# A change to a kernel

A Trainium2 kernel in raw Bass. Each change is traced through the code before it is run; then its result is given, and at the end why.

## The inputs

From the reference program:

~~~python
kernel_name = 'mk_decoder_preln_d2_seqx_r8_a07fb5'
~~~

The reference program's inputs, by name, type and shape:

~~~text
x: float32 [1, 1024, 128]
ctx_768: float32 [1, 6404, 96]
L0_attn_w_q: float32 [128, 128]
L0_attn_w_k: float32 [128, 128]
L0_attn_w_v: float32 [128, 128]
L0_attn_w_o: float32 [128, 128]
L0_xattn_wq: float32 [128, 128]
L0_xattn_bq: float32 [128]
L0_xattn_wk: float32 [96, 128]
L0_xattn_bk: float32 [128]
L0_xattn_wv: float32 [96, 128]
L0_xattn_bv: float32 [128]
L0_xattn_wo: float32 [128, 128]
L0_xattn_bo: float32 [128]
L0_ffn_rw1: float32 [128, 512]
L0_ffn_rb1: float32 [512]
L0_ffn_rw2: float32 [512, 8]
L0_ffn_rb2: float32 [8]
L0_ffn_W1: float32 [8, 128, 512]
L0_ffn_b1: float32 [8, 512]
L0_ffn_W2: float32 [8, 512, 128]
L0_ffn_b2: float32 [8, 128]
L1_attn_Wq: float32 [128, 128]
L1_attn_bq: float32 [128]
L1_attn_Wdown: float32 [128, 32]
L1_attn_bdown: float32 [32]
L1_attn_Wup: float32 [32, 256]
L1_attn_bup: float32 [256]
L1_attn_Wout: float32 [128, 128]
L1_attn_bout: float32 [128]
L1_xattn_w_q: float32 [128, 1024]
L1_xattn_w_kv: float32 [96, 2048]
L1_xattn_w_out: float32 [1024, 128]
L1_xattn_b_out: float32 [128]
L1_ffn_Wg: float32 [128, 8]
L1_ffn_bg: float32 [8]
L1_ffn_W1: float32 [8, 128, 512]
L1_ffn_W2: float32 [8, 512, 128]
L1_ffn_W3: float32 [8, 128, 512]
~~~

## The kernel

This version passes the check below. Parts that the changes do not touch are left out, as marked.

~~~python
from contextlib import ExitStack
import numpy as np
import concourse.bass as bass
from concourse import mybir
from concourse.alu_op_type import AluOpType as ALU
F32, BF16, F32R = mybir.dt.float32, mybir.dt.bfloat16, mybir.dt.float32r
ACT = mybir.ActivationFunctionType
AX = mybir.AxisListType.X
P = 128
T, D = 1024, 128
TT = T // P
HALF = 512
HALVES = T // HALF
HEADS, DH = 16, D // 16
NCTX, DC = 6404, 96
KT = -(-NCTX // P)
NPAD = KT * P
LAST_ROWS = NCTX - (KT - 1) * P
EPS = 1e-5
MASKED = -1e30
GROUP = 4
GROUPS = HEADS // GROUP
PARTS = 3
PRODUCTS = ((0, 0), (0, 1), (1, 0), (1, 1), (0, 2), (2, 0))
ROWS = (0, 8, 16, 24, 40, 48)
ROW = 32
DH2 = 64
FF, FC, EXPERTS = 512, 4, 8
LATENT = 32
class Mem:
    def __init__(self, nc, stack, prefix):
        self.nc, self.stack, self.prefix, self.sems = nc, stack, prefix, []
        stack.callback(self.zero_semaphores)
    def zero_semaphores(self):
        if self.sems:
            self.nc.clear_and_free_semaphores(self.sems)
            self.nc.all_engine_barrier()
    def sb(self, name, shape, dtype=F32):
        return self.stack.enter_context(self.nc.sbuf_tensor(f"{self.prefix}_{name}", shape, dtype))
    def sem(self, name):
        self.sems.append(self.nc.alloc_semaphore(name=f"{self.prefix}_{name}"))
        return self.sems[-1]
# ... lines 43 to 51 left out
def layernorm(nc, name, x, xn, xnT, ident, PS):
    with ExitStack() as stack:
        m = Mem(nc, stack, name)
# ... lines 55 to 58 left out
        square = m.sb("square", [P, TT, D])
# ... lines 60 to 62 left out
        block = stack.enter_context(nc.Block())
        @block.vector
        def _(dve):
            step = chained(dve, chain)
            step(dve.tensor_reduce(stat[:, :], x[:, :, :], AX, ALU.add))
            step(dve.tensor_scalar(stat[:, :], stat[:, :], 1.0 / D, None, ALU.mult))
            step(dve.tensor_tensor(xn[:, :, :], x[:, :, :], stat[:, :].unsqueeze(2).to_broadcast([P, TT, D]),
                                   ALU.subtract))
            step(dve.tensor_tensor(square[:, :, :], xn[:, :, :], xn[:, :, :], ALU.mult))
            step(dve.tensor_reduce(var[:, :], square[:, :, :], AX, ALU.add))
            dve.tensor_scalar(var[:, :], var[:, :], 1.0 / D, EPS, ALU.mult, ALU.add).then_inc(var_ready, 1)
            dve.wait_ge(rstd_ready, 1)
            dve.tensor_tensor(xn[:, :, :], xn[:, :, :], rstd[:, :].unsqueeze(2).to_broadcast([P, TT, D]),
                              ALU.mult).then_inc(xn_ready, 1)
            dve.wait_ge(turned, 1)
            dve.tensor_copy(xnT[:, 0:HALF], PS[:, 0, :]).then_inc(copied, 1)
        @block.gpsimd
        def _(pool):
            pool.memset(power[:, :], -0.5).then_inc(power_set, 1)
            pool.wait_ge(power_set, 1)
            pool.wait_ge(var_ready, 1)
            pool.tensor_tensor(rstd[:, :], var[:, :], power[:, :], ALU.pow).then_inc(rstd_ready, 1)
        @block.tensor
        def _(pe):
            pe.wait_ge(xn_ready, 1)
            for t in range(TT):
                i = pe.transpose(PS[:, t // 4, (t % 4) * P:(t % 4 + 1) * P], xn[:, t, :], ident[:, :])
                if t % 4 == 3:
                    i.then_inc(turned, 1)
        @block.scalar
# ... lines 93 to 100 stand in the diff
    fills += [("k", c, min(HALF, ntiles * P - c)) for c in range(0, ntiles * P, HALF)]
    with ExitStack() as stack:
        s = Mem(nc, stack, name)
        rest = s.sb("rest", [P, 2, HALF])
        parts = s.sb("parts", [P, RING, PARTS, HALF], BF16)
        biased = s.sb("biased", [P, 2, HALF])
        filled, biased_ok, part1, rest1 = s.sem("filled"), s.sem("biased_ok"), s.sem("part1"), s.sem("rest1")
# ... lines 108 to 114 stand in the diff
        def _(pe):
            for n, (kind, c, w) in enumerate(fills):
                if n >= 2:
                    pe.wait_ge(rest1, n - 1)
                if kind == "q":
                    i = pe.matmul(PS[:, n % 2, 0:w], wq, qsrcT[0:P, c:c + w], start=True, stop=True)
                else:
                    i = pe.matmul(PS[:, n % 2, 0:w], wk, keysT[0:krows, c:c + w], start=True, stop=True)
                i.then_inc(filled, 1)
            for t in range(ntiles):
                b = t // 4
                if t % 4 == 0 and b >= 4:
                    pe.wait_ge(v_copied, b - 3)
                i = pe.matmul(PS[:, 4 + b % 4, (t % 4) * P:(t % 4 + 1) * P], keysT[0:krows, t * P:(t + 1) * P], wv,
                              start=True, stop=True)
                if t % 4 == 3 or t == ntiles - 1:
                    i.then_inc(v_filled, 1)
        @block.scalar
        def _(act):
            def second(n):
                w = fills[n][2]
                act.wait_ge(rest1, n + 1)
                act.activation(parts[:, n % RING, 1, 0:w], rest[:, n % 2, 0:w], ACT.Copy).then_inc(part2, 1)
            for n, (kind, c, w) in enumerate(fills):
                act.wait_ge(filled, n + 1)
                if n >= RING:
                    act.wait_ge(out[n % RING], 16 * PARTS * (n // RING))
                if kind == "q":
                    if n >= 2:
                        act.wait_ge(rest1, n - 1)
                    act.activation(biased[:, n % 2, 0:w], PS[:, n % 2, 0:w], ACT.Identity,
                                   bias=bq if bq is not None else 0.0).then_inc(biased_ok, 1)
                    act.wait_ge(biased_ok, n + 1)
                source = biased if kind == "q" else PS
                act.activation(parts[:, n % RING, 0, 0:w], source[:, n % 2, 0:w], ACT.Copy).then_inc(part1, 1)
                if n >= 1:
                    second(n - 1)
            second(len(fills) - 1)
        @block.vector
        def _(dve):
# ... lines 155 to 167 left out
                    third(n - 1)
            third(len(fills) - 1)
            for b in range(vbanks):
                k = min(4, ntiles - 4 * b)
                dve.wait_ge(v_filled, b + 1)
                dve.tensor_copy(Vall[:, 4 * b:4 * b + k, :, 0:DH],
                                PS[:, 4 + b % 4, 0:k * P].rearrange("p (t h d) -> p t h d", t=k, h=HEADS)
                                ).then_inc(v_copied, 1)
        @block.gpsimd
        def _(pool):
            pool.memset(Vall[:, 0:ntiles, :, DH:DH + 1], 1.0).then_inc(ones_set, 1)
            if nkeys % P:
                pool.wait_ge(ones_set, 1)
# ... lines 181 to 191 stand in the diff
                sp.wait_ge(part3, n + 1)
                dst = qparts if kind == "q" else kparts
                for j in range(PARTS):
# ... lines 195 to 201 stand in the diff
    NCH = -(-nkeys // HALF)
    PIECE = 4
    PIECES = -(-NCH // PIECE)
    UNITS = GROUPS * HALVES
    QT = HALF // P
    RING, PV, SIDE, BANKS = 3, 4, 5, 3
    AHEAD = 4 if causal else 10
    LOADS = 16 * 2 * len(PRODUCTS)
    def keys_of(n):
        return (n % HALVES + 1) * HALF if causal else nkeys
    def tiles_of(n):
        return -(-keys_of(n) // P)
    def items_of(n):
        items = []
        for c in range(-(-keys_of(n) // HALF)):
            for a in range(2):
                for qt in range(QT):
                    end = (n % HALVES * QT + qt + 1) * P if causal else nkeys
# ... lines 220 to 222 left out
    base = [0]
    for n in range(UNITS):
        base.append(base[-1] + tiles_of(n))
    STEPS = base[UNITS]
# ... lines 227 to 232 left out
    for j in range(STEPS):
        n = unit_of[j]
        goal = ends[n + 1] + AHEAD if n + 1 < UNITS else len(maxima)
        before = ends[n] + AHEAD
        goal = before + -(-(goal - before) * (j + 1 - base[n]) // tiles_of(n))
        goal = min(len(maxima), goal)
        items = maxima[taken:goal]
        if n + 1 < UNITS and turned == n + 1 and (taken >= ends[n + 1] + 1 or j + 1 == base[n + 1]):
# ... lines 241 to 246 left out
        if n >= 1 and j == base[n] + 2:
# ... lines 248 to 253 left out
    for item in order:
# ... lines 255 to 258 left out
        elif item[0] == "o":
# ... lines 260 to 268 left out
    def cols(n):
        return slice(n % HALVES * HALF, (n % HALVES + 1) * HALF)
    PSf = PS[:, :, :].rearrange("p a b -> p (a b)")
    with ExitStack() as stack:
        m = Mem(nc, stack, name)
        prob = m.sb("prob", [P, RING, GROUP, HALF])
# ... lines 275 to 277 left out
        inv = m.sb("inv", [P, QT, GROUP])
        pieces_set, staged, row_cleared = m.sem("pieces_set"), m.sem("staged"), m.sem("row_cleared")
        first_loaded = [m.sem(f"first_loaded{i}") for i in range(PIECES)]
        k_loaded, q_loaded = [m.sem("k_loaded0"), m.sem("k_loaded1")], [m.sem("q_loaded0"), m.sem("q_loaded1")]
        max_scored, dve_freed, top_ready = m.sem("max_scored"), m.sem("dve_freed"), m.sem("top_ready")
        top_turned, negated = m.sem("top_turned"), m.sem("negated")
        scored, exped, pv_done = m.sem("scored"), m.sem("exped"), m.sem("pv_done")
        out_copied, out_turned, inverted = m.sem("out_copied"), m.sem("out_turned"), m.sem("inverted")
        block = stack.enter_context(nc.Block())
        @block.gpsimd
        def _(pool):
            for g in range(GROUPS):
                if g >= 1:
# ... lines 291 to 296 stand in the diff
                    for s in range(2):
                        r = 64 * s + ROW
                        pool.memset(Qst[r:r + 1, (g + 1) % 2, :, :], 0.0).then_inc(row_cleared, 1)
                        pool.wait_ge(row_cleared, 2 * (g - 1) + s + 1)
        @block.sync
        def _(sp):
            def load(dst, src, g, at, part_of, done):
                for i, r in enumerate(ROWS):
                    heads = src[PRODUCTS[i][part_of], g * GROUP * DH:(g + 1) * GROUP * DH, at].rearrange(
                        "(a s d) n -> s d a n", s=2, d=DH)
                    for s in range(2):
                        sp.dma_start(dst[64 * s + r:64 * s + r + DH, g % 2, :, at], heads[s]).then_inc(done, 16)
            load(Qst, qparts, 0, slice(0, T), 1, q_loaded[0])
            for i, done in enumerate(first_loaded):
                load(Kst, kparts, 0, slice(i * PIECE * HALF, min(NT * P, (i + 1) * PIECE * HALF)), 0, done)
            for g in range(1, GROUPS):
                if g >= 2:
                    sp.wait_ge(scored, 2 * base[2 * (g - 1)])
                load(Qst, qparts, g, slice(0, T), 1, q_loaded[g % 2])
                load(Kst, kparts, g, slice(0, NT * P), 0, k_loaded[g % 2])
        @block.tensor
        def _(pe):
# ... lines 319 to 322 left out
            def take(item):
                p, n = place[item], item[1]
                g = n // HALVES
                if item[0] == "m":
                    c, a, qt, w = item[2:]
                    if n % HALVES == 0 and a == 0 and qt == 0:
                        if c == 0:
# ... lines 330 to 332 left out
                            elif g >= 2:
# ... lines 334 to 337 left out
                    at = n % HALVES * HALF + qt * P
                    diagonal = causal and c * HALF + w == at + P
                    for s in range(2):
                        wait_place(p + s)
                    for s in range(2):
                        rows = slice(64 * s, 64 * s + 64)
                        i = pe.matmul(PS[:, bank(p + s), 0:w], Qst[rows, g % 2, a, at:at + P],
                                      Kst[rows, g % 2, a, c * HALF:c * HALF + w], start=True, stop=True,
                                      tile_position=(64 * s, 0))
                    if diagonal:
                        identb, by_query, _ = masks
                        for s in range(2):
                            i = pe.matmul(PS[:, bank(p + s), w - P:w], identb[:, :], by_query[:, :], start=False,
                                          stop=True, skip_group_check=True)
                    i.then_inc(max_scored, 1)
                elif item[0] == "t":
# ... lines 354 to 356 left out
                    for s in range(2):
                        r = 64 * s + ROW
                        for qt in range(QT):
                            k = (a * QT + qt) * 2 + s
                            i = pe.matmul(PS[r:r + 1, bank(p), qt * P:(qt + 1) * P], top[:, n % 2, k:k + 1],
                                          ident[:, :], start=True, stop=True, tile_position=(0, r))
                    i.then_inc(top_turned, 1)
                else:
                    wait_place(p)
                    pe.wait_ge(out_copied, n + 1)
                    for qt in range(QT):
                        i = pe.transpose(PS[:, bank(p), qt * P:(qt + 1) * P], heads_out[:, qt * P:(qt + 1) * P],
                                         ident[:, :])
                    i.then_inc(out_turned, 1)
            def score(j, a):
                n, e = unit_of[j], 2 * j + a
                g, kt = n // HALVES, j - base[n]
# ... lines 374 to 379 left out
                for s in range(2):
                    rows = slice(64 * s, 64 * s + 64)
                    i = pe.matmul(PS[:, 2 * (e % 2) + s, :], Kst[rows, g % 2, a, kt * P:(kt + 1) * P],
                                  Qst[rows, g % 2, a, cols(n)], start=True, stop=not masked, tile_position=(64 * s, 0))
                if masked:
                    identb, _, by_key = masks
# ... lines 386 to 389 left out
            def weigh(j):
# ... lines 391 to 393 left out
                if kt == 0:
                    if n >= 1:
                        pe.wait_ge(out_copied, n)
                    if n % HALVES == 0:
                        pe.wait_ge(staged, n // HALVES + 1)
# ... lines 399 to 418 left out
        def _(act):
# ... lines 420 to 426 left out
            def copy_out(n):
                act.wait_ge(pv_done, base[n + 1])
# ... lines 429 to 451 left out
        def _(dve):
# ... lines 453 to 478 left out
            dve.memset(top_piece[:, :, :, :], MASKED).then_inc(pieces_set, 1)
# ... lines 480 to 487 left out
def project_out(nc, name, PS, O, x, w, bias_row, ones_row, ident):
    with ExitStack() as stack:
        m = Mem(nc, stack, name)
        OT = m.sb("OT", [P, T])
        turned, copied, summed, added = m.sem("turned"), m.sem("copied"), m.sem("summed"), m.sem("added")
        block = stack.enter_context(nc.Block())
        @block.tensor
        def _(pe):
            for t in range(TT):
                i = pe.transpose(PS[:, t // 4, (t % 4) * P:(t % 4 + 1) * P], O[:, t, :], ident[:, :])
                if t % 4 == 3:
                    i.then_inc(turned, 1)
            pe.wait_ge(copied, 2)
            for t in range(TT):
                at = PS[:, 2 + t // 4, (t % 4) * P:(t % 4 + 1) * P]
                i = pe.matmul(at, OT[:, t * P:(t + 1) * P], w, start=True, stop=bias_row is None)
                if bias_row is not None:
                    i = pe.matmul(at, ones_row, bias_row, start=False, stop=True)
            i.then_inc(summed, 1)
        @block.scalar
        def _(act):
            for b in range(2):
                act.wait_ge(turned, b + 1)
                act.activation(OT[:, b * HALF:(b + 1) * HALF], PS[:, b, :], ACT.Copy).then_inc(copied, 1)
        @block.vector
        def _(dve):
            dve.wait_ge(summed, 1)
            dve.tensor_tensor(flat(x[:, :, :]), flat(x[:, :, :]), flat(PS[:, 2:4, :]), ALU.add).then_inc(added, 1)
def attend_over_heads(nc, name, PS, xnT, O, A, ones_row):
# ... lines 517 to 529 left out
    with ExitStack() as stack:
        m = Mem(nc, stack, name)
        wq, wdown = m.sb("wq", [P, D]), m.sb("wdown", [P, LATENT])
        wup, bq = m.sb("wup", [LATENT + 1, 2 * D]), m.sb("bq", [1, D])
# ... lines 534 to 543 left out
        loaded, one_set, lat_ready = m.sem("loaded"), m.sem("one_set"), m.sem("lat_ready")
# ... lines 545 to 548 left out
        block = stack.enter_context(nc.Block())
        @block.sync
        def _(sp):
            for dst, src in ((wq[:, :], A["mla_wq"]), (wdown[:, :], A["mla_wdown"]), (wup[:, :], A["mla_wup"]),
                             (bq[:, :], A["mla_bq"]), (bdown[:, :], A["mla_bdown"]), (trig[:, :, :, :], A["trig"])):
                sp.dma_start(dst, src).then_inc(loaded, 16)
        @block.tensor
        def _(pe):
            pe.wait_ge(loaded, 96)
            for hf in range(HALVES):
                i = pe.matmul(PS[0:LATENT, hf, :], wdown[:, :], xnT[:, hf * HALF:(hf + 1) * HALF],
                              start=True, stop=True)
            i.then_inc(lat_filled, 1)
            for t in range(TT):
                at = PS[:, 2 + t // 4, (t % 4) * P:(t % 4 + 1) * P]
                pe.matmul(at, xnT[:, t * P:(t + 1) * P], wq[:, :], start=True, stop=False)
                i = pe.matmul(at, ones_row, bq[:, :], start=False, stop=True)
            i.then_inc(filled, 1)
            pe.wait_ge(lat_ready, 1)
            pe.wait_ge(one_set, 1)
            for t in range(TT):
                i = pe.matmul(PS[:, 4 + t // 2, (t % 2) * 2 * D:(t % 2 + 1) * 2 * D], latent[:, t * P:(t + 1) * P],
                              wup[:, :], start=True, stop=True)
            i.then_inc(filled, 1)
        @block.scalar
        def _(act):
            act.wait_ge(lat_filled, 1)
            act.activation(latent[0:LATENT, :], flat(PS[0:LATENT, 0:2, :]), ACT.Identity,
                           bias=bdown[:, :]).then_inc(lat_ready, 1)
            act.wait_ge(filled, 1)
            act.activation(flat(raw_q[:, :, :]), flat(PS[:, 2:4, :]), ACT.Copy).then_inc(copied, 1)
            act.wait_ge(filled, 2)
            kv = PS[:, 4:8, :].rearrange("p b (u h c) -> p (b u) h c", u=2, h=HEADS)
            act.activation(raw_k[:, :, :, :], kv[:, :, :, 0:DH], ACT.Copy).then_inc(copied, 1)
            act.activation(v[:, :, :, :], kv[:, :, :, DH:2 * DH], ACT.Copy).then_inc(copied, 1)
            act.wait_ge(shifted, 1)
            a = att[:, :, :, :].rearrange("p t h g -> p (t h g)")
            act.activation(a, a, ACT.Exp, scale=1.0 / float(np.sqrt(DH))).then_inc(exped, 1)
        def rope(engine, step, dst, src, a, b, done):
# ... lines 588 to 595 left out
            engine.tensor_tensor(dst[:, :, :, HQ:DH], a, b, ALU.add).then_inc(done, 1)
        @block.gpsimd
        def _(pool):
            pool.memset(latent[LATENT:LATENT + 1, :], 1.0).then_inc(one_set, 1)
            pool.wait_ge(copied, 2)
            pool.wait_ge(loaded, 96)
            rope(pool, chained(pool, pchain), k, raw_k, u1[:, :, :, :], u2[:, :, :, :], k_ready)
            pool.wait_ge(k_ready, 1)
            pool.wait_ge(q_ready, 1)
            for i, n in enumerate(of_pool):
                if i >= 2:
                    pool.wait_ge(reduced, i - 1)
                if i == SCORES_OF_POOL:
                    pool.wait_ge(divided, 1)
                product(pool, n, prod[:, i % 2, :], q, k, att, v).then_inc(multiplied, 1)
        @block.vector
        def _(dve):
            step = chained(dve, chain)
            dve.wait_ge(copied, 1)
            dve.wait_ge(loaded, 96)
# ... lines 616 to 649 left out
def attend_wide_heads(nc, name, PS, ident, ctxT, xnT, x, O, A, ones_row):
# ... lines 651 to 656 left out
    QH = TT // HALVES
# ... lines 658 to 710 left out
    with ExitStack() as stack:
# ... lines 712 to 715 left out
        wk, wq, wv = m.sb("wk", [DC, 2, P]), m.sb("wq", [P, 2, P]), m.sb("wv", [DC, 2, DH2])
        wo, bo, ones_col = m.sb("wo", [P, 2, D]), m.sb("bo", [1, D]), m.sb("ones_col", [P, 1])
# ... lines 718 to 730 left out
        block = stack.enter_context(nc.Block())
        @block.gpsimd
        def _(pool):
            pool.memset(outU, 0.0).then_inc(out_copied, 1)
            pool.wait_ge(out_copied, 1)
            for n, (at, value) in enumerate((
                    (kB[DH2:P, :, :].bitcast(F32), 0.0), (qB[DH2:P, :, :].bitcast(F32), 0.0),
                    (kB[DH2:DH2 + 1, :, 0:NCTX].bitcast(F32), 1.0), (ones_col[:, :], 1.0))):
                pool.memset(at, value).then_inc(zeroed, 1)
# ... lines 740 to 747 left out
            with pool.Fori(0, PAIRS) as p:
                for u in range(2):
                    h = p * 2 + u
                    for kt in range(1, KT):
# ... lines 752 to 754 left out
                        pool.wait_ge(exped, h * KT + (kt + 3))
                        if kt == 1:
                            pool.tensor_tensor(so_far, prob[:, buffer(u, 0), :], now, ALU.add).then_inc(summed, 2)
                        else:
                            pool.wait_ge(summed, h * KT + (kt + RING))
                            pool.tensor_tensor(so_far, so_far, now, ALU.add).then_inc(summed, 1)
        @block.sync
        def _(sp):
            def load_head(head, u):
                sp.dma_start(wk[:, u, :].unsqueeze(1), A["x1_wk"][:, head, :]).then_inc(w_loaded[u], 16)
                sp.dma_start(wq[:, u, :].unsqueeze(1), A["x1_wq"][:, head, :]).then_inc(w_loaded[u], 16)
            def load_out(head, u):
                sp.dma_start(wo[:, u, :].unsqueeze(1), A["x1_wo"][:, head, :]).then_inc(wo_loaded[u], 16)
            def load_values(cols, u):
                sp.dma_start(wv[:, u, :], A["x1_wv"][:, cols]).then_inc(wv_loaded[u], 16)
            sp.dma_start(bo[:, :], A["x1_bo"]).then_inc(bo_loaded, 16)
# ... lines 771 to 784 left out
            sp.wait_ge(side_filled, side_base(HEADS - 2) + (orders[False].index(finish[-1]) + 1))
# ... lines 786 to 788 left out
        def _(pe):
            def side(item, i, v, act0, dve0, copy0, order):
# ... lines 791 to 803 left out
                if item[0] == "s":
                    for t in range(QH):
                        at = (item[1] * QH + t) * P
# ... lines 807 to 835 left out
                else:
                    for t in range(QH):
                        at = item[1] * QH + t
# ... lines 839 to 841 left out
            def head(p, u, h, last):
                v = 1 - u
                plan, order = plans[last], orders[last]
                done = [0]
# ... lines 846 to 852 left out
                def take(item):
                    if item == ("s", 0):
                        pe.wait_ge(summed, h * KT + RING)
# ... lines 856 to 859 left out
                def score(kt, hf):
                    at = PS[:, 2 * scores_set(u, kt) + hf, :]
# ... lines 862 to 865 left out
                def weigh(kt):
                    f = kt // 4
                    pe.wait_ge(exped, h * KT + (kt + 3))
# ... lines 869 to 878 left out
                for kt in range(KT):
                    items = list(plan[kt])
                    pe.wait_ge(exped, h * KT + (kt + 1))
# ... lines 882 to 911 left out
            pe.wait_ge(out_copied, HEADS + 1)
            pe.wait_ge(summed, HEADS * KT + RING)
# ... lines 914 to 920 left out
        def _(act):
            def side(item, i, h, v):
# ... lines 923 to 925 left out
                act.wait_ge(side_filled, (i + 1) if h is None else side_base(h) + (i + 1))
                if item[0] == "q":
                    cols = slice(item[1] * HALF, (item[1] + 1) * HALF)
                    act.activation(qA[:, v, cols], PS[:, bank, :], ACT.Copy).then_inc(hi_copied, 1)
                    act.activation(qB[0:DH2, v, cols], PS[0:DH2, bank, :], ACT.Copy).then_inc(hi_copied, 1)
# ... lines 931 to 934 left out
                elif item[0] == "t":
                    cols = slice(item[1] * HALF, (item[1] + 1) * HALF)
                    act.activation(qB[DH2:DH2 + 1, v, cols], PS[DH2:DH2 + 1, bank, :], ACT.Copy,
                                   scale=-1.0).then_inc(act_freed, 1)
                else:
                    f = item[1]
                    k = min(4, KT - 4 * f)
                    if h is not None:
                        used = 4 * f - 5 if item[0] == "v" else 4 * VF - 5
                        act.wait_ge(pv_done, h * KT + (used + 1 + RING))
# ... lines 945 to 947 left out
            def head(p, u, h, last):
                plan = plans[last]
                done = 0
# ... lines 951 to 975 left out
        def _(dve):
            def side(item, i, h, v, order, outputs):
# ... lines 978 to 984 left out
                if item[0] == "q":
                    cols = slice(item[1] * HALF, (item[1] + 1) * HALF)
# ... lines 987 to 1016 left out
            def head(p, u, h, last):
                plan, order = plans[last], orders[last]
                done = 0
# ... lines 1020 to 1025 left out
                dve.wait_ge(pv_done, (h + 1) * KT + RING)
# ... lines 1027 to 1043 left out
            dve.wait_ge(added, (HEADS + 1) * HALVES * (QH - 1) + 1)
            dve.wait_ge(dve_freed, dve_base(HEADS - 1) + dves(ends, len(ends)))
            dve.tensor_tensor(flat(x[:, :, :]), flat(x[:, :, :]), flat(PS[:, 0:2, :]), ALU.add).then_inc(bias_added, 1)
def experts(nc, name, PS, ident, xn, xnT, x, A, ones_row, second):
    W = 3
    with ExitStack() as stack:
# ... lines 1050 to 1073 left out
        block = stack.enter_context(nc.Block())
# ... lines 1075 to 1077 left out
        def _(sp):
            sp.dma_start(bias_g[:, :], A[name + "_bg"]).then_inc(small, 16)
            if second:
                sp.dma_start(wg[:, 0, :], A[name + "_wg"]).then_inc(small, 16)
            else:
                for dst, src in ((wg[:, :, :], "_wg"), (rw1[:, :], "_rw1"), (rb1[:, :], "_rb1"),
                                 (b2[:, :, :], "_b2")):
                    sp.dma_start(dst, A[name + src]).then_inc(small, 16)
            def load(e, u):
                sp.dma_start(w1[:, u, :].unsqueeze(1), A[name + "_w1"][:, e, :]).then_inc(w_loaded[u], 16)
                sp.dma_start(w2[:, u, :, :].unsqueeze(1), A[name + "_w2"][:, e, :, :]).then_inc(w_loaded[u], 16)
                if second:
                    sp.dma_start(w3[:, u, :].unsqueeze(1), A[name + "_w3"][:, e, :]).then_inc(w_loaded[u], 16)
                else:
                    sp.dma_start(b1[:, u, :].unsqueeze(1), A[name + "_b1"][:, e, :]).then_inc(w_loaded[u], 16)
            load(bass.ds(0, 1), 0)
            load(bass.ds(1, 1), 1)
            with sp.Fori(0, EXPERTS // 2 - 1) as i:
                for u in range(2):
                    sp.wait_ge(y_filled, i * 2 + (u + 1))
                    load(bass.ds(i * 2 + (u + 2), 1), u)
        @block.gpsimd
        def _(pool):
            for e in range(EXPERTS):
                pool.memset(order[:, :, e:e + 1], float(EXPERTS - e)).then_inc(order_set, 1)
        @block.tensor
        def _(pe):
# ... lines 1105 to 1113 left out
            for t in range(TT):
                at = PS[:, 4, t * EXPERTS:(t + 1) * EXPERTS]
                for c in range(1 if second else FC):
                    src = xnT if second else router[:, c, :]
# ... lines 1118 to 1121 left out
            with pe.Fori(0, EXPERTS // 2) as i2:
                for u in range(2):
# ... lines 1124 to 1131 left out
                    src = xsT if second else xnT
# ... lines 1133 to 1144 left out
                    for t in range(TT):
                        at = PS[:, 4 + t // 4, (t % 4) * P:(t % 4 + 1) * P]
# ... lines 1147 to 1184 left out
        def _(dve):
# ... lines 1186 to 1192 left out
            for top, hot in ((m1, hot1), (m2, hot2)):
# ... lines 1194 to 1198 left out
                if hot is hot1:
# ... lines 1200 to 1208 left out
            if second:
                step(dve.tensor_tensor(x[:, :, :], x[:, :, :], xn[:, :, :], ALU.add))
            step(dve.tensor_tensor(gates[:, :, :], hot1[:, :, :], hot2[:, :, :], ALU.add))
            dve.tensor_copy(scaled[:, 0, 0:1], gates[:, 0, 0:1]).then_inc(gated, 1)
            with dve.Fori(0, EXPERTS // 2) as i2:
                for u in range(2):
                    e = i2 * 2 + u
                    gate = gates[:, :, bass.ds(e, 1)].to_broadcast([P, TT, D])
                    if second:
                        dve.tensor_tensor(xs[:, :, :], xn[:, :, :], gate, ALU.mult).then_inc(xs_ready, 1)
# ... lines 1219 to 1232 left out
                        dve.tensor_tensor(x[:, :, :], x[:, :, :], scaled[:, :, :], ALU.add).then_inc(y_added, 1)
                        dve.wait_ge(y_added, e + 1)
def decoder(nc, A, out):
    with ExitStack() as stack:
        m = Mem(nc, stack, "k")
        PS = stack.enter_context(nc.psum_tensor("PS", [P, 8, HALF], F32))
        x, xn, xnT = m.sb("x", [P, TT, D]), m.sb("xn", [P, TT, D]), m.sb("xnT", [P, T])
        O = m.sb("O", [P, TT, D])
        ident, identb = m.sb("ident", [P, P]), m.sb("identb", [P, P], BF16)
        ones = m.sb("ones", [1, P])
        ones_row = ones[:, :]
        ctxT = m.sb("ctxT", [DC + 1, NPAD])
        kparts = nc.dram_tensor("kparts", (PARTS, P, NPAD), BF16, kind="Internal").ap()
# ... lines 1246 to 1312 stand in the diff
        with ExitStack() as s0:
            a = Mem(nc, s0, "mla")
            wout, bout = a.sb("wout", [P, D]), a.sb("bout", [1, D])
            with ExitStack() as s1:
                b = Mem(nc, s1, "start2")
                loaded = b.sem("loaded")
                block = s1.enter_context(nc.Block())
                @block.sync
                def _(sp):
                    sp.dma_start(wout[:, :], A["mla_wout"]).then_inc(loaded, 16)
                    sp.dma_start(bout[:, :], A["mla_bout"]).then_inc(loaded, 16)
                    sp.wait_ge(loaded, 32)
            attend_over_heads(nc, "mla", PS, xnT, O, A, ones_row)
            project_out(nc, "out2", PS, O, x, wout[:, :], bout[:, :], ones_row, ident)
        layernorm(nc, "norm4", x, xn, xnT, ident, PS)
        attend_wide_heads(nc, "att2", PS, ident, ctxT, xnT, x, O, A, ones_row)
        layernorm(nc, "norm5", x, xn, xnT, ident, PS)
        experts(nc, "f1", PS, ident, xn, xnT, x, A, ones_row, True)
        with ExitStack() as s1:
            b = Mem(nc, s1, "end")
            stored = b.sem("stored")
            block = s1.enter_context(nc.Block())
            @block.sync
            def _(sp):
                sp.dma_start(out.rearrange("o (t p) d -> p (o t) d", p=P), x[:, :, :]).then_inc(stored, 16)
                sp.wait_ge(stored, 16)
def layouts(i):
# ... lines 1340 to 1344 left out
    ctxT = z((DC + 1, NPAD), np.float32)
    ctxT[:DC, :NCTX] = arr("ctx_768")[0].T
    ctxT[DC, :NCTX] = 1.0
    wkv = arr("L1_xattn_w_kv")
    inner = HEADS * DH2
    def twice(w):
        w = w.reshape(w.shape[0], HEADS, DH2)
        return np.concatenate([np.concatenate([w, w], axis=2), z((w.shape[0], 1, 2 * DH2), np.float32)], axis=1)
    wo = z((2, DH2, 1 + HEADS, D), np.float32)
    wo[:, :, 1:] = arr("L1_xattn_w_out").reshape(HEADS, DH2, D).transpose(1, 0, 2)
    freq = 1.0 / 10000.0 ** (np.arange(0, DH, 2, dtype=np.float32) / DH)
    angle = (np.arange(T, dtype=np.float32)[:, None] * freq.astype(np.float32)[None, :]).astype(np.float32)
    trig = np.stack([np.cos(angle), np.sin(angle)]).astype(np.float32).reshape(2, TT, P, DH // 2).transpose(2, 0, 1, 3)
    return {
        "x": arr("x")[0], "ctxT": ctxT,
        "self_w": np.stack([arr("L0_attn_w_" + c).T for c in "qkvo"], axis=1),
        "x0_w": np.stack([arr("L0_xattn_wq"), arr("L0_xattn_wo")], axis=1),
        "x0_wkv": np.stack([np.concatenate([arr("L0_xattn_w" + c), arr("L0_xattn_b" + c)[None]]) for c in "kv"], axis=1),
        "x0_bq": arr("L0_xattn_bq")[:, None], "x0_bo": arr("L0_xattn_bo")[None],
        "f0_bg": arr("L0_ffn_rb2")[None], "f0_wg": rows(arr("L0_ffn_rw2"), FC), "f0_rw1": arr("L0_ffn_rw1"),
        "f0_rb1": arr("L0_ffn_rb1").reshape(FC, P).T, "f0_b1": arr("L0_ffn_b1").reshape(EXPERTS, FC, P).transpose(2, 0, 1),
        "f0_b2": arr("L0_ffn_b2")[None], "f0_w1": arr("L0_ffn_W1").transpose(1, 0, 2),
        "f0_w2": arr("L0_ffn_W2").reshape(EXPERTS, FC, P, D).transpose(2, 0, 1, 3),
# ... lines 1368 to 1371 left out
        "x1_wq": twice(arr("L1_xattn_w_q")), "x1_wk": twice(wkv[:, :inner]), "x1_wv": np.concatenate([wkv[:, inner:], z((DC, P - DH2), np.float32)], axis=1),
        "x1_wo": wo.reshape(2 * DH2, 1 + HEADS, D), "x1_bo": arr("L1_xattn_b_out")[None],
        "f1_bg": arr("L1_ffn_bg")[None], "f1_wg": arr("L1_ffn_Wg"), "f1_w1": arr("L1_ffn_W1").transpose(1, 0, 2),
        "f1_w3": arr("L1_ffn_W3").transpose(1, 0, 2),
        "f1_w2": arr("L1_ffn_W2").reshape(EXPERTS, FC, P, D).transpose(2, 0, 1, 3),
    }
def kernel(**inputs):
# ... lines 1379 to 1381 left out
    arrays, A = {}, {}
    for name, a in layouts(inputs).items():
        a = np.ascontiguousarray(a)
        arrays[f"in_{name}"] = a
        A[name] = nc.dram_tensor(f"in_{name}", a.shape, mybir.dt.from_np(a.dtype), kind="ExternalInput").ap()
    out = nc.dram_tensor("out_x", (1, T, D), F32, kind="ExternalOutput").ap()
    decoder(nc, A, out)
    r = run_bass_kernel_spmd(nc, [arrays], core_ids=[0])
    return r.results[0]["out_x"]
~~~

## The check

Each version is built for the chip and then run in the instruction-level simulator with its race detector on. The run must end, and the outputs must be finite and agree with the reference within bounds. A version can fail by a data race, a semaphore race, a deadlock, NaN or inf, wrong values, a read of memory that it has not written, or a refusal by the build. The simulator fills memory that was never written with NaN and refuses most reads of bytes that still belong to an earlier tile.

## Change 1, to the kernel above

~~~diff
--- before.py
+++ after.py
@@ -93,8 +93,7 @@
         def _(act):
             act.wait_ge(turned, 2)
             act.activation(xnT[:, HALF:T], PS[:, 1, :], ACT.Copy).then_inc(copied, 1)
-def project_small_heads(nc, name, m, PS, keysT, krows, nkeys, wk, wv, qsrcT, wq, bq, kparts, qparts, Vall,
-                        Kstack, Qstack, Vst):
+def project_small_heads(nc, name, m, PS, keysT, krows, nkeys, wk, wv, qsrcT, wq, bq, kparts, qparts, Vall):
     ntiles = -(-nkeys // P)
     RING = 3
     fills = [("q", f * HALF, HALF) for f in range(HALVES)]
@@ -108,7 +107,6 @@
         part2, part3 = s.sem("part2"), s.sem("part3")
         out = [s.sem(f"out{b}") for b in range(RING)]
         v_filled, v_copied, ones_set = s.sem("v_filled"), s.sem("v_copied"), s.sem("ones_set")
-        cleared = s.sem("cleared")
         vbanks = -(-ntiles // 4)
         block = stack.enter_context(nc.Block())
         @block.tensor
@@ -181,11 +179,6 @@
                 pool.memset(Vall[:, ntiles - 1, :, DH:DH + 1], 0.0).then_inc(ones_set, 1)
                 pool.wait_ge(ones_set, 2)
                 pool.memset(Vall[0:nkeys % P, ntiles - 1, :, DH:DH + 1], 1.0).then_inc(ones_set, 1)
-            for tile in (Kstack[:, :, :, :], Qstack[:, :, :, :], Vst[:, :, :, :]):
-                pool.memset(tile, 0.0).then_inc(cleared, 1)
-            pool.wait_ge(cleared, 3)
-            for s_ in range(2):
-                pool.memset(Kstack[64 * s_ + ROW:64 * s_ + ROW + 1, :, :, 0:nkeys], 1.0).then_inc(cleared, 1)
         @block.sync
         def _(sp):
             for n, (kind, c, w) in enumerate(fills):
@@ -195,7 +188,7 @@
                     sp.dma_start(dst[j, :, c:c + w], parts[:, n % RING, j, 0:w]).then_inc(out[n % RING], 16)
             for b in range(RING):
                 sp.wait_ge(out[b], 16 * PARTS * len(fills[b::RING]))
-def attend_small_heads(nc, name, PS, ident, kparts, qparts, Vall, Kst, Qst, Vst, O, nkeys, masks):
+def attend_small_heads(nc, name, PS, ident, kparts, qparts, Vall, Kst, Qst, Vst, O, nkeys, masks, spare=None):
     scale = 1.0 / float(np.sqrt(DH))
     causal = masks is not None
     NT = -(-nkeys // P)
@@ -291,6 +284,8 @@
                     pool.wait_ge(pv_done, base[2 * g])
                 pool.tensor_copy(Vst[:, :, :, 0:DH + 1],
                                  Vall[:, 0:NT, g * GROUP:(g + 1) * GROUP, :]).then_inc(staged, 1)
+                if spare is not None:
+                    spare(pool, g)
                 if 2 <= g + 1 < GROUPS:
                     pool.wait_ge(scored, 2 * base[2 * g])
                     pool.wait_ge(staged, g + 1)
@@ -1246,67 +1241,92 @@
         qparts = nc.dram_tensor("qparts", (PARTS, P, T), BF16, kind="Internal").ap()
         kparts0 = nc.dram_tensor("kparts0", (PARTS, P, T), BF16, kind="Internal").ap()
         qparts0 = nc.dram_tensor("qparts0", (PARTS, P, T), BF16, kind="Internal").ap()
-        with ExitStack() as s0:
-            a = Mem(nc, s0, "self")
-            w = a.sb("w", [P, 4, D])
-            Vall = a.sb("Vall", [P, TT, HEADS, DH + 1])
-            Kstack, Qstack = a.sb("Kstack", [P, 2, 2, T], BF16), a.sb("Qstack", [P, 2, 2, T], BF16)
-            Vst = a.sb("Vst", [P, TT, GROUP, 32])
-            by_query, by_key = a.sb("by_query", [P, P], BF16), a.sb("by_key", [P, 2 * HALF - P], BF16)
-            with ExitStack() as s1:
-                b = Mem(nc, s1, "start")
-                loaded, set_, made = b.sem("loaded"), b.sem("set"), b.sem("made")
-                block = s1.enter_context(nc.Block())
-                @block.sync
-                def _(sp):
-                    sp.dma_start(x[:, :, :], A["x"].rearrange("(t p) d -> p t d", p=P)).then_inc(loaded, 16)
-                    sp.dma_start(w[:, :, :], A["self_w"]).then_inc(loaded, 16)
-                    sp.dma_start(ctxT[:, :], A["ctxT"]).then_inc(loaded, 16)
-                    sp.wait_ge(loaded, 48)
-                @block.gpsimd
-                def _(pool):
-                    pool.memset(ident[:, :], 0.0).then_inc(set_, 1)
-                    pool.memset(identb[:, :], 0.0).then_inc(set_, 1)
-                    pool.memset(by_query[:, :], 0.0).then_inc(set_, 1)
-                    pool.memset(by_key[:, :], 0.0).then_inc(set_, 1)
-                    pool.memset(ones[:, :], 1.0).then_inc(set_, 1)
-                    pool.wait_ge(set_, 5)
-                    for t in (ident, identb):
-                        pool.affine_select(out=t[:, :], in_=t[:, :], compare_op=ALU.not_equal, fill=1.0, base=0,
-                                           pattern=[[-1, P]], channel_multiplier=1).then_inc(made, 1)
-                    pool.affine_select(out=by_query[:, :], in_=by_query[:, :], compare_op=ALU.is_ge, fill=MASKED,
-                                       base=0, pattern=[[-1, P]], channel_multiplier=1).then_inc(made, 1)
-                    pool.affine_select(out=by_key[:, :], in_=by_key[:, :], compare_op=ALU.is_ge, fill=MASKED,
-                                       base=-(HALF - P), pattern=[[1, 2 * HALF - P]],
-                                       channel_multiplier=-1).then_inc(made, 1)
-            layernorm(nc, "norm0", x, xn, xnT, ident, PS)
-            project_small_heads(nc, "proj0", a, PS, xnT, P, T, w[:, 1, :], w[:, 2, :], xnT, w[:, 0, :], None,
-                                kparts0, qparts0, Vall, Kstack, Qstack, Vst)
-            attend_small_heads(nc, "att0", PS, ident, kparts0, qparts0, Vall, Kstack, Qstack, Vst, O, T,
-                               (identb, by_query, by_key))
-            project_out(nc, "out0", PS, O, x, w[:, 3, :], None, ones_row, ident)
-        with ExitStack() as s0:
-            a = Mem(nc, s0, "cross")
-            w, wkv, bq, bo = (a.sb("w", [P, 2, D]), a.sb("wkv", [DC + 1, 2, D]), a.sb("bq", [P, 1]),
-                              a.sb("bo", [1, D]))
-            Vall = a.sb("Vall", [P, KT, HEADS, DH + 1])
-            Kstack, Qstack = a.sb("Kstack", [P, 2, 2, NPAD], BF16), a.sb("Qstack", [P, 2, 2, T], BF16)
-            Vst = a.sb("Vst", [P, KT, GROUP, 32])
-            with ExitStack() as s1:
-                b = Mem(nc, s1, "start1")
-                loaded = b.sem("loaded")
-                block = s1.enter_context(nc.Block())
-                @block.sync
-                def _(sp):
-                    for dst, src in ((w[:, :, :], "x0_w"), (wkv[:, :, :], "x0_wkv"), (bq[:, :], "x0_bq"),
-                                     (bo[:, :], "x0_bo")):
-                        sp.dma_start(dst, A[src]).then_inc(loaded, 16)
-                    sp.wait_ge(loaded, 64)
-            layernorm(nc, "norm1", x, xn, xnT, ident, PS)
-            project_small_heads(nc, "proj1", a, PS, ctxT, DC + 1, NCTX, wkv[:, 0, :], wkv[:, 1, :], xnT, w[:, 0, :],
-                                bq[:, :], kparts, qparts, Vall, Kstack, Qstack, Vst)
-            attend_small_heads(nc, "att1", PS, ident, kparts, qparts, Vall, Kstack, Qstack, Vst, O, NCTX, None)
-            project_out(nc, "out1", PS, O, x, w[:, 1, :], bo[:, :], ones_row, ident)
+        with ExitStack() as s_cross:
+            c = Mem(nc, s_cross, "cross")
+            cw, wkv, bq, bo = (c.sb("w", [P, 2, D]), c.sb("wkv", [DC + 1, 2, D]), c.sb("bq", [P, 1]),
+                               c.sb("bo", [1, D]))
+            Kcross, Qcross = c.sb("Kstack", [P, 2, 2, NPAD], BF16), c.sb("Qstack", [P, 2, 2, T], BF16)
+            Vcross = c.sb("Vst", [P, KT, GROUP, 32])
+            ctx_loaded, cross_cleared = c.sem("ctx_loaded"), c.sem("cleared")
+            def ones_rows(pool, stack_, s, keys, done):
+                r = 64 * s + ROW
+                return pool.memset(stack_[r:r + 1, :, :, 0:keys], 1.0).then_inc(done, 1)
+            def clear_cross(pool, g):
+                if g == 0:
+                    pool.memset(Kcross[:, :, :, :], 0.0).then_inc(cross_cleared, 1)
+                    pool.wait_ge(cross_cleared, 1)
+                elif g == 1:
+                    pool.memset(Qcross[:, :, :, :], 0.0).then_inc(cross_cleared, 1)
+                    pool.memset(Vcross[:, :, :, :], 0.0).then_inc(cross_cleared, 1)
+                    pool.wait_ge(cross_cleared, 3)
+                    ones_rows(pool, Kcross, 0, NCTX, cross_cleared)
+                    pool.wait_ge(cross_cleared, 4)
+                elif g == 2:
+                    ones_rows(pool, Kcross, 1, NCTX, cross_cleared)
+                    pool.wait_ge(cross_cleared, 5)
+            with ExitStack() as s0:
+                a = Mem(nc, s0, "self")
+                w = a.sb("w", [P, 4, D])
+                Vall = a.sb("Vall", [P, TT, HEADS, DH + 1])
+                Kstack, Qstack = a.sb("Kstack", [P, 2, 2, T], BF16), a.sb("Qstack", [P, 2, 2, T], BF16)
+                Vst = a.sb("Vst", [P, TT, GROUP, 32])
+                by_query, by_key = a.sb("by_query", [P, P], BF16), a.sb("by_key", [P, 2 * HALF - P], BF16)
+                with ExitStack() as s1:
+                    b = Mem(nc, s1, "start")
+                    loaded, set_, made = b.sem("loaded"), b.sem("set"), b.sem("made")
+                    block = s1.enter_context(nc.Block())
+                    @block.sync
+                    def _(sp):
+                        sp.dma_start(x[:, :, :], A["x"].rearrange("(t p) d -> p t d", p=P)).then_inc(loaded, 16)
+                        sp.dma_start(w[:, :, :], A["self_w"]).then_inc(loaded, 16)
+                        for dst, src in ((cw[:, :, :], "x0_w"), (wkv[:, :, :], "x0_wkv"), (bq[:, :], "x0_bq"),
+                                         (bo[:, :], "x0_bo")):
+                            sp.dma_start(dst, A[src]).then_inc(ctx_loaded, 16)
+                        for at in range(0, NPAD, HALF):
+                            cols = slice(at, min(NPAD, at + HALF))
+                            sp.dma_start(ctxT[:, cols], A["ctxT"][:, cols]).then_inc(ctx_loaded, 16)
+                        sp.wait_ge(loaded, 32)
+                    @block.gpsimd
+                    def _(pool):
+                        pool.memset(ident[:, :], 0.0).then_inc(set_, 1)
+                        pool.memset(identb[:, :], 0.0).then_inc(set_, 1)
+                        pool.memset(by_query[:, :], 0.0).then_inc(set_, 1)
+                        pool.memset(by_key[:, :], 0.0).then_inc(set_, 1)
+                        pool.memset(ones[:, :], 1.0).then_inc(set_, 1)
+                        pool.wait_ge(set_, 5)
+                        for t in (ident, identb):
+                            pool.affine_select(out=t[:, :], in_=t[:, :], compare_op=ALU.not_equal, fill=1.0, base=0,
+                                               pattern=[[-1, P]], channel_multiplier=1).then_inc(made, 1)
+                        pool.affine_select(out=by_query[:, :], in_=by_query[:, :], compare_op=ALU.is_ge, fill=MASKED,
+                                           base=0, pattern=[[-1, P]], channel_multiplier=1).then_inc(made, 1)
+                        pool.affine_select(out=by_key[:, :], in_=by_key[:, :], compare_op=ALU.is_ge, fill=MASKED,
+                                           base=-(HALF - P), pattern=[[1, 2 * HALF - P]],
+                                           channel_multiplier=-1).then_inc(made, 1)
+                        pool.memset(Kstack[:, :, :, :], 0.0).then_inc(set_, 1)
+                        pool.memset(Qstack[:, :, :, :], 0.0).then_inc(set_, 1)
+                        pool.memset(Vst[:, :, :, :], 0.0).then_inc(set_, 1)
+                        pool.wait_ge(set_, 8)
+                        for s in range(2):
+                            ones_rows(pool, Kstack, s, T, set_)
+                layernorm(nc, "norm0", x, xn, xnT, ident, PS)
+                project_small_heads(nc, "proj0", a, PS, xnT, P, T, w[:, 1, :], w[:, 2, :], xnT, w[:, 0, :], None,
+                                    kparts0, qparts0, Vall)
+                attend_small_heads(nc, "att0", PS, ident, kparts0, qparts0, Vall, Kstack, Qstack, Vst, O, T,
+                                   (identb, by_query, by_key), clear_cross)
+                project_out(nc, "out0", PS, O, x, w[:, 3, :], None, ones_row, ident)
+            with ExitStack() as s0:
+                a = Mem(nc, s0, "cross1")
+                Vall = a.sb("Vall", [P, KT, HEADS, DH + 1])
+                layernorm(nc, "norm1", x, xn, xnT, ident, PS)
+                with ExitStack() as s1:
+                    block = s1.enter_context(nc.Block())
+                    @block.sync
+                    def _(sp):
+                        sp.wait_ge(ctx_loaded, 16 * (4 + -(-NPAD // HALF)))
+                project_small_heads(nc, "proj1", a, PS, ctxT, DC + 1, NCTX, wkv[:, 0, :], wkv[:, 1, :], xnT,
+                                    cw[:, 0, :], bq[:, :], kparts, qparts, Vall)
+                attend_small_heads(nc, "att1", PS, ident, kparts, qparts, Vall, Kcross, Qcross, Vcross, O, NCTX, None)
+                project_out(nc, "out1", PS, O, x, cw[:, 1, :], bo[:, :], ones_row, ident)
         layernorm(nc, "norm2", x, xn, xnT, ident, PS)
         experts(nc, "f0", PS, ident, xn, xnT, x, A, ones_row, False)
         layernorm(nc, "norm3", x, xn, xnT, ident, PS)
~~~

### Trace

1. The hunks, in order.
- Hunk 1: `project_small_heads` loses the parameters `Kstack, Qstack, Vst`.
- Hunk 2: its semaphore `cleared` is removed.
- Hunk 3: its three zero memsets, `pool.wait_ge(cleared, 3)` and the two ones-row memsets on partitions 32 and 96 are removed.
- Hunk 4: `attend_small_heads` gains `spare=None`.
- Hunk 5: `spare(pool, g)` is called on GpSimd after the `Vst` copy of each group.
- Hunk 6: `cw, wkv, bq, bo, Kcross, Qcross, Vcross`, `ctx_loaded` and `cross_cleared` move to an outer scope. The start block issues the cross loads and 13 `ctxT` loads on `ctx_loaded` and waits `loaded >= 32`. It also clears the self stacks on `set_`. `clear_cross` runs inside att0. A new block waits on `ctx_loaded` before proj1. Block `start1` is removed.

2. Does the count on `ctx_loaded` match? KT = ceil(6404/128) = 51, NPAD = 6528. `range(0, 6528, 512)` gives 0, 512, ..., 6144, which is 13 loads; the last covers columns 6144:6528, 384 wide, inside both tensors. With four weight loads there are 17 DMAs, 272 in total. The wait is `16 * (4 + -(-NPAD // HALF))` = 16 × (4 + 13) = 272. The Trainium skill, "DMA: Bandwidth & Descriptors", warns that DMAs sharing a semaphore can fill each other's partial counts, and that only the full count means the data landed. 272 is the full total, reachable only when all 17 have completed.

3. Does `loaded` still match? Two DMAs, `x` and `w`, give 32, and `sp.wait_ge(loaded, 32)` asks for the full total. The removed `ctxT` increment accounts for the drop from 48.

4. Who reads the `ctx_loaded` tensors first, and is the wait ahead of it? The removed `start1` block took `sp.wait_ge(loaded, 64)` with it, and the start block no longer waits for `ctxT`. `ctxT`, `wkv`, `cw[:, 0, :]` and `bq` are first passed to proj1, `cw[:, 1, :]` and `bo` to out1. norm0, proj0, att0, out0 and norm1 receive none of them; proj0 has `keysT = xnT` and `bq = None`. The new block with the 272 wait stands directly before proj1. PE in proj1 has no wait of its own before `wq` at n = 0, so the order runs through the block's end. The Trainium skill does not say what a block's end does. The printed kernel hands data over this way throughout: `ident` is incremented on `made`, which nobody waits for, and `wout` in `start2` is covered only by a sync wait in a one-engine block, the same shape as the new one. The order is therefore 272 reached, block end, proj1.

5. Is it a fault that 17 DMAs stay in flight across block ends and semaphore clears? `zero_semaphores` clears only `self.sems` of its own `Mem`. `ctx_loaded` belongs to `c`, which is cleared when `s_cross` exits, after the 272 wait. The clears of `start`, norm0, proj0, att0, out0 and norm1 touch other semaphores, and `ctx_loaded` stays allocated, so no inner name can take its number. The destinations are allocated in `c` or `m`, outside every inner scope, so no inner tensor overlaps them during the flight. Whether a block end accepts unawaited DMAs is builder behaviour that the printed lines do not show.

6. The `set_` sequence on GpSimd. Five memsets bring it to 5, `wait_ge(set_, 5)` follows. The three new memsets come after that wait in the stream and bring 6, 7, 8. `wait_ge(set_, 8)` is the total issued so far, so only all eight meet it. The ones rows then bring 9 and 10 and overwrite partitions 32 and 96 of `Kstack`, after the zero fill has completed. Those two rows are disjoint. Neighbours: the four `affine_select` touch `ident, identb, by_query, by_key`, none of the three stacks. Increments 9 and 10 are not awaited; like those on `made`, they are followed by the block end and then the clear, since the block entered `s1` after the `Mem` callback and exits first.

7. Does the earlier clearing of the self stacks survive to att0? `Kstack, Qstack, Vst` are not passed to norm0 or proj0 any longer, and they stay allocated in `a`. `ones_rows(pool, Kstack, s, T, set_)` covers `0:T`, equal to the old `0:nkeys` with nkeys = 1024. Contents at att0 entry are those of the old code.

8. `clear_cross` by hand, GROUPS = 4.
- g = 0: `Kcross` zeroed, count 1, wait for 1.
- g = 1: `Qcross`, `Vcross` zeroed, counts 2 and 3, wait for 3; ones row 32, count 4, wait for 4.
- g = 2: ones row 96, count 5, wait for 5.
- g = 3: nothing.
Every wait equals the total issued before it, so no other increment can meet it. Both ones rows follow the wait for 1, which orders them behind the zero fill of `Kcross`. Columns 6404:6528 of the ones rows stay 0, as with the old `0:nkeys`. Shapes, dtypes and start partitions are those of the removed memsets, all SBUF, which GpSimd can write. att1 gets no `spare`, so the semaphore is counted once.

9. Can the insertion deadlock att0 or break its orders? The new waits depend only on GpSimd's own memsets, so they add delay and no cycle. The neighbours are the `Vst` copy before, incrementing `staged`, and `wait_ge(scored, ...)`, `wait_ge(staged, g + 1)` after; their counts are unchanged and their tensors differ from the cross stacks. For g = 1 and 2 the `row_cleared` memsets come later than before. The PE wait on them is in lines left out (330 to 337); program order on GpSimd among the old instructions is kept.

10. Do the cross stacks hold stale or foreign bytes? They are allocated before `self`, so they alias nothing of att0, and each is fully written by a memset before att1. `Vall` of `cross1` reuses the bytes of `self` after out0's `all_engine_barrier`; proj1 writes columns 0:8 for all 51 tiles and column 8 by memset. Names use prefixes `cross_`, `self_`, `cross1_`, with no duplicate.

11. Space per partition. Base: x, xn, xnT, O 16384; ident 512; identb 256; ones 512; ctxT 26112; sum 43776. Cross: cw 1024, wkv 1024, bq 4, bo 512, Kcross 52224, Qcross 8192, Vcross 51×4×32×4 = 26112; sum 89092. Self: w 2048, Vall 4608, Kstack 8192, Qstack 8192, Vst 4096, by_query 256, by_key 1792; sum 29184. att0: `prob` 3×4×512×4 = 24576 plus tiles in lines left out. Total 186628. The att1 peak is unchanged: 43776 + 89092 + 29376 (`Vall`) + 24576 = 186820, a total the old cross stage already held. On these tiles the new att0 total lies 192 bytes below it, with NCH 2 against 13 in the lines left out, and about 208 KiB usable leave about 26000 before the tiles in lines left out. Semaphores grow by two during self.

12. Weighing. No count mismatch, cycle, unwritten read or overflow follows from the printed lines. The riskiest new access is the read of `ctxT`, `wkv`, `cw` and `bq` in proj1 after loads left in flight since the start block; `sp.wait_ge(ctx_loaded, 16 * (4 + -(-NPAD // HALF)))` at 272 closes it. The remaining doubt is the treatment of unawaited DMAs at block ends. The version is expected to pass.

Verdict before the run: it passes the check (chance of passing: 85 in 100).

### Result

The version failed with a data race.

~~~text
RaceCondition: Serialization hazard (Pool instruction with Q7 core 6 writing SBUF partitions 96-111 then Pool instruction with Q7 core 0 writing SBUF partitions 96-111): the earlier instruction is Pool instruction #32 and engine Pool is only synchronized with Pool instructions through #31 when the current instruction issues; two Q7 cores both reading, or both writing, the same 16 SBUF partitions at the same time can corrupt data and hang the Pool engine (seen on trn2 hardware). Make the Pool engine wait for the earlier instruction's completion before it issues the current one.
Earlier instruction:
I-328 :  PL TensorCopy wait:S[att0_pv_done]>=24 out=[dt.float32@self_Vst_set:[[1024, 128], [32, 32], [1, 9]]] in=[dt.float32@self_Vall_set+72:[[1152, 128], [144, 8], [1, 36]]]  update:S[att0_staged]++1
Current instruction:
I-329 :  PL Memset out=[dt.bfloat16@cross_Kstack_set+2506752:[[26112, 1], [6528, 4], [1, 6404]]] mode=Const constant=16256  update:S[cross_cleared]++1
~~~

## Trying a fix

The message pairs two Pool writes on partitions 96-111: I-328, the 128-partition `Vst` copy, where core 6 serves 96-111, and I-329, the `Kcross` ones row. The cores are counted from the operand's start partition, so the memset starting at 96 is core 0's. `pv_done` >= 24 is `base[4]`, since causal units take 4 and 8 tiles; hence g = 2. There `clear_cross` goes straight from the copy to `ones_rows(pool, Kcross, 1, ...)`; `wait_ge(staged, g + 1)` comes after `spare`. At g = 1, the wait for 3 on later full-height memsets intervenes. The `spare` call set this off. The repair must await the copy before the row; a `staged` wait before the call covers every group. The start block's rows already follow `wait_ge(set_, 8)`.

~~~diff
--- before.py
+++ after.py
@@ -286,4 +286,5 @@
                                  Vall[:, 0:NT, g * GROUP:(g + 1) * GROUP, :]).then_inc(staged, 1)
                 if spare is not None:
+                    pool.wait_ge(staged, g + 1)
                     spare(pool, g)
                 if 2 <= g + 1 < GROUPS:
~~~

At group g the copies have raised `staged` to exactly g + 1, so the wait is met only by the copy just issued, and core 6 has finished before core 0 starts on partition 96. The count comes from Pool alone, so no cycle is added, and the later wait for the same value still holds. No space or semaphore is added. What remains is a fault hidden behind att0, such as the treatment of the `ctx_loaded` loads or att1's left-out lines. Chance of passing: 88 in 100.

The patched version passed the check.

The run confirms that ordering the group's `Vst` copy ahead of `spare(pool, g)` removes the race, and that no second fault lay behind it in the check; the patched version was not run on a chip. The patch cures the fault and keeps the whole change. Only g = 2 needs the wait: at g = 0 and 1 the copy is followed by a full-height memset, in which each core keeps its own 16 partitions.

## Why change 1 failed

The rule comes from the message: two Q7 cores both reading, or both writing, the same 16 SBUF partitions need a wait between them. Sharing a tensor is not needed. The Trainium skill, "GPSIMD Engine Reference", agrees that consecutive Pool instructions are no barrier between cores. Before the change, the row-96 memsets stood behind `pool.wait_ge(cleared, 3)` and, for `Qst`, `pool.wait_ge(staged, g + 1)`. The hazard is real on trn2.

The trace in hindsight. Step 9 went wrong in what it drew from "their counts are unchanged and their tensors differ from the cross stacks". Those words are true, but it assumed that neighbours on GpSimd need ordering only when they share a tensor, and it never paired the `Vst` copy with the first instruction of each `clear_cross` branch. Step 8 listed "g = 2: ones row 96, count 5, wait for 5" and, beyond counts and shapes, checked its order only behind the `Kcross` zero fill.

The printed code held a sign. The old loop has `pool.wait_ge(staged, g + 1)` ahead of the single-row `Qst` memsets, although `Qst` and `Vst` are different tensors, and a `row_cleared` wait after each row. Step 9 quoted the `staged` wait without asking what it guarded; the patched version puts the same wait ahead of the `spare` call. The counts in steps 2, 6 and 8 hold; step 12's "riskiest" access was not the fault, and its expectation of a pass was wrong.

To carry over. When a GpSimd compute instruction is inserted next to another, count the Q7 cores from each operand's start partition. Where two different cores both read, or both write, the same 16 SBUF partitions, as with a one-row memset at partition 96 behind a full-width write, check on every loop trip for a wait that orders the later instruction behind the earlier one, even if the tensors differ. That wait may be on a full-height instruction issued in between, as at g = 1. An existing same-engine wait between unrelated tensors may mark such a hazard.
